# A change to a kernel

A Trainium2 kernel in Tile for eight cores. Each change is traced through the code before it is run; then its result is given, and at the end why.

## The inputs

From the reference program:

~~~python
kernel_name = 'mk_recurrent_d1_jaxref_r8_d59457'
~~~

The reference program's inputs, by name, type and shape, before any split over the cores:

~~~text
L0_attn_x: bfloat16 [4, 1024, 256]
L0_attn_l_q1: bfloat16 [8]
L0_attn_l_k1: bfloat16 [8]
L0_attn_l_q2: bfloat16 [8]
L0_attn_l_k2: bfloat16 [8]
L0_attn_wq: bfloat16 [512, 256]
L0_attn_wk: bfloat16 [512, 256]
L0_attn_wv: bfloat16 [256, 256]
L0_attn_wo: bfloat16 [256, 256]
L0_ffn_router_weight: bfloat16 [8, 256]
L0_ffn_router_bias: bfloat16 [8]
L0_ffn_gate_up_proj: bfloat16 [8, 256, 512]
L0_ffn_gate_up_proj_bias: bfloat16 [8, 512]
L0_ffn_down_proj: bfloat16 [8, 256, 256]
L0_ffn_down_proj_bias: bfloat16 [8, 256]
~~~

## The kernel

This version passes the check below. Lines that stand in the diff are not repeated here, as marked.

~~~python
# ... lines 1 to 4 stand in the diff
from concourse import mybir
from concourse.kernels.custom_comms.mesh import tile_mesh_allgather_device
BF = mybir.dt.bfloat16
F16 = mybir.dt.float16
F32 = mybir.dt.float32
I32 = mybir.dt.int32
ALU = mybir.AluOpType
AF = mybir.ActivationFunctionType
AX = mybir.AxisListType
L_INIT = 0.8 - 0.6 * math.exp(-0.3)
# ... lines 15 to 34 stand in the diff
    for _ in range(iters):
        nc.vector.scalar_tensor_tensor(a[:], y, -0.5, y, ALU.mult, ALU.mult)
        nc.vector.tensor_tensor(a[:], a[:], v, ALU.mult)
        nc.vector.scalar_tensor_tensor(y, a[:], 1.5, y, ALU.add, ALU.mult)
# ... lines 39 to 58 stand in the diff
        ps_sc = es.enter_context(tc.tile_pool(name="ps_sc", bufs=2, space=bass.MemoryType.PSUM))
        ps_1 = es.enter_context(tc.tile_pool(name="ps_1", bufs=1, space=bass.MemoryType.PSUM))
# ... lines 61 to 109 stand in the diff
                ps = sc_tile()
                pv = ps[:].bitcast(BF).rearrange("p a b -> p (a b)")
                for t in range(nt):
# ... lines 113 to 120 stand in the diff
        rstd = cp.tile([128, 8], F32, name="rstd")
# ... lines 122 to 130 stand in the diff
                V.bn_aggr(mv[:, j], st[:, j])
            V.tensor_scalar_add(ve[:, sl], mv[:, sl, 1], 1e-5)
            _rsqrt(nc, wk, rstd[:, sl], ve[:, sl], [128, 4], "ln", 3)
            for j in js:
                V.tensor_scalar(xn[:, j], xs[:, j], mv[:, j, 0:1], rstd[:, j:j + 1], ALU.subtract, ALU.mult)
            ps = sc_tile()
            pv = ps[:].bitcast(F16).rearrange("p a b -> p (a b)").rearrange("p (h c) -> p h c", h=2)
            for h in range(2):
# ... lines 139 to 250 stand in the diff
            for dst, off in ((G_, 0), (U_, 1)):
# ... lines 252 to 259 stand in the diff
            gl = wk.tile([128, 2, 256], F16, name="gl")
            V.scalar_tensor_tensor(gl[:], G_[:], 7.0, th[:], ALU.min, ALU.mult)
            uc = wk.tile([128, 2, 256], F16, name="uc")
            V.tensor_scalar(uc[:], U_[:], 8.0, -6.0, ALU.min, ALU.max)
            uw = wk.tile([128, 2, 256], F16, name="uw")
            G.tensor_tensor(uw[:], uc[:], W[:, e, 256 * c:256 * c + 256].unsqueeze(1).to_broadcast([128, 2, 256]), ALU.mult)
            ac = wk.tile([128, 2, 256], F16, name="ac")
            V.tensor_tensor(ac[:], uw[:], gl[:], ALU.mult)
            for tt in range(2):
                for m in range(2):
                    PE.matmul(psy[:, tt, :], ac[:, m, 128 * tt:128 * tt + 128], dw[:, e, m, :], start=(e == 0 and m == 0 and tt == 0), stop=False)
        def moe_end(c, psy):
            for tt in range(2):
                PE.matmul(psy[:, tt, :], wT[:, 256 * c + 128 * tt:256 * c + 128 * tt + 128], dnb2[:], start=False, stop=tt == 1)
            th = wk.tile([128, 2, 256], F32, name="sth")
# ... lines 275 to 287 stand in the diff
            Pr[m] = [cp.tile([128, 2, 256 * (m + 1)], BF, name=f"P{m}_{i}") for i in range(NR)]
# ... lines 289 to 295 stand in the diff
                P = P0[:, 2 * pr:2 * pr + 2, :]
            else:
                P = Pr[m][cnt[m] % NR]
                cnt[m] += 1
                P = P[:]
            order = [2 * m + 1, 2 * m] + list(range(2 * m))
            nb = (len(order) + 3) // 4
            for b in range(nb):
                blk = order[4 * b:4 * b + 4]
                ps = sc_tile()
                for i, j in enumerate(blk):
                    for r2 in range(2):
                        r = r0 + r2
                        lo = 64 if (j == 2 * m + 1 or m == 0) else 0
                        PE.matmul(ps[:, r2, 128 * i + lo:128 * i + 128], kT[32 * r:32 * r + 32, t, 128 * j:128 * j + 128],
# ... lines 311 to 351 stand in the diff
            ms = wk.tile([128, 64], F32, name="ms")
            V.tensor_reduce(ms[:], sq[:], AX.X, ALU.add)
            V.tensor_scalar(ms[:], ms[:], 0.25, 1e-6, ALU.mult, ALU.add)
            rr = wk.tile([128, 64], F32, name="rr")
            _rsqrt(nc, wk, rr[:], ms[:], [128, 64], "rms", 2)
            on = wk.tile([128, 64, 4], F16, name="on")
            V.tensor_tensor(on[:], omf.rearrange("p (g k) -> p g k", k=4), rr[:].unsqueeze(2).to_broadcast([128, 64, 4]), ALU.mult)
            pst = ps_1.tile([128, 8, 33], F32, name="psA", tag="psA")
            ptv = pst[:].rearrange("p a b -> p (a b)").bitcast(F16)
            onf = on[:].rearrange("p g k -> p (g k)")
            for h in range(2):
                PE.transpose(ptv[:, 128 * h:128 * h + 128], onf[:, 128 * h:128 * h + 128], id16[:])
            oT = wk.tile([128, 2, 128], F16, name="oT")
            V.tensor_copy(oT[:].rearrange("p a b -> p (a b)"), ptv[:, 0:256])
# ... lines 366 to 384 stand in the diff
~~~

## The check

Each version is built for the chip and then run in the instruction-level simulator with its race detector on. The run must end, and the outputs must be finite and agree with the reference within bounds. A version can fail by a data race, a semaphore race, a deadlock, NaN or inf, wrong values, a read of memory that it has not written, or a refusal by the build. The simulator fills memory that was never written with NaN and refuses most reads of bytes that still belong to an earlier tile. Tile gives a tile its slot at its first write; tiles of one tag take their slots in the order in which the code first writes them, while other ready work may be reordered; a deadlock over slots is found when the kernel is built.

## Change 1, to the kernel above

~~~diff
--- before.py
+++ after.py
@@ -1,4 +1,6 @@
 import math
+from contextlib import ExitStack
+import ml_dtypes
 import numpy as np
 import concourse.bass as bass
 import concourse.tile as tile
@@ -15,20 +17,21 @@
 SCALE = 1.0 / math.sqrt(32.0)
 T7 = math.tanh(0.851 * 7.0)
 RSQRT_MAGIC = 0x5F3759DF
+Y_LO, Y_HI = 1e-29, 1e32
 def input_shard_spec():
     return {"L0_attn_x": (("core_a", "core_b"), None, None)}
 def _consts():
     ident = np.eye(128, dtype=np.float32)
-    tris, nats = [], []
+    tris, nats, natf = [], [], []
     for par in (0, 1):
-        k = np.arange(128)
-        own = k < 64
-        kg = np.where(own, 2 * k + par, 2 * (k - 64) + 1 - par)
+        kg = np.arange(128)
         qg = 2 * np.arange(64) + par
         vis = kg[:, None] <= qg[None, :]
         tris.append(np.concatenate([vis, vis], 1).astype(np.float32))
         nats.append(np.concatenate([np.where(vis.T, 0.0, -1e30)] * 2, 0).astype(np.float32))
-    return ident, np.stack(tris), np.stack(nats)
+        vf = np.arange(256)[None, :] <= (2 * np.arange(128) + par)[:, None]
+        natf.append(np.where(vf, 0.0, -1e30).astype(np.float32))
+    return ident, np.stack(tris), np.stack(nats), np.stack(natf)
 def _rsqrt(nc, pool, y, v, shape, tag, iters):
     a = pool.tile(shape, F32, name=f"{tag}_a", tag=f"{tag}_a")
     nc.vector.tensor_scalar(y.bitcast(I32), v.bitcast(I32), -0.5, float(RSQRT_MAGIC), ALU.mult, ALU.add)
@@ -39,20 +42,14 @@
 def kernel(tc, ins, outs):
     nc = tc.nc
     V, A, G, PE, SP = nc.vector, nc.scalar, nc.gpsimd, nc.tensor, nc.sync
-    ident_np, tri_np, nat_np = _consts()
-    import ml_dtypes
+    ident_np, tri_np, nat_np, natf_np = _consts()
     bf = ml_dtypes.bfloat16
     c_ident = nc.inline_tensor(ident_np.astype(bf), name="c_ident")
     c_tri = nc.inline_tensor(tri_np.astype(bf), name="c_tri")
     c_nat = nc.inline_tensor(nat_np.astype(bf), name="c_nat")
-    sel_np = np.zeros((128, 8, 256), np.float32)
-    for e in range(8):
-        sel_np[e, e, :] = 1.0
-    c_sel = nc.inline_tensor(sel_np.astype(bf), name="c_sel")
-    par = nc.sync.partition_id() & 1
+    c_natf = nc.inline_tensor(natf_np.astype(bf), name="c_natf")
     x_in = ins["L0_attn_x"]
     out = outs[0]
-    from contextlib import ExitStack
     with ExitStack() as es:
         cp = es.enter_context(tc.tile_pool(name="cp", bufs=1))
         wk = es.enter_context(tc.tile_pool(name="wk", bufs=2))
@@ -61,49 +58,64 @@
         dp = es.enter_context(tc.tile_pool(name="dp", bufs=1, space=bass.MemoryType.DRAM))
         def sc_tile():
             return ps_sc.tile([128, 2, 512], F32, name="sc", tag="sc")
-        xv = x_in[0].rearrange("(j i two) d -> two i j d", j=8, two=2)
+        xv = x_in[0].rearrange("(j p) d -> p j d", p=128)
         xs = cp.tile([128, 8, 256], BF, name="xs")
-        SP.dma_start(xs[0:64, 0:4], xv[bass.ds(par, 1), :, 0:4].rearrange("o i j d -> (o i) j d"))
-        SP.dma_start(xs[64:128, 0:4], xv[bass.ds(1 - par, 1), :, 0:4].rearrange("o i j d -> (o i) j d"))
-        SP.dma_start(xs[0:64, 4:8], xv[bass.ds(par, 1), :, 4:8].rearrange("o i j d -> (o i) j d"))
-        SP.dma_start(xs[64:128, 4:8], xv[bass.ds(1 - par, 1), :, 4:8].rearrange("o i j d -> (o i) j d"))
+        for i in range(4):
+            SP.dma_start(xs[:, 2 * i:2 * i + 2], xv[:, 2 * i:2 * i + 2])
         ident = cp.tile([128, 128], BF, name="ident")
         A.dma_start(ident[:], c_ident[:, :])
         wq_n = cp.tile([128, 4, 256], BF, name="wq_n")
         wk_n = cp.tile([128, 4, 256], BF, name="wk_n")
         wv_n = cp.tile([128, 2, 256], BF, name="wv_n")
         wo_n = cp.tile([128, 2, 256], BF, name="wo_n")
+        A.dma_start(wq_n[:], ins["L0_attn_wq"].rearrange("(t p) d -> p t d", p=128))
         A.dma_start(wk_n[:], ins["L0_attn_wk"].rearrange("(t p) d -> p t d", p=128))
-        A.dma_start(wq_n[:], ins["L0_attn_wq"].rearrange("(t p) d -> p t d", p=128))
         A.dma_start(wv_n[:], ins["L0_attn_wv"].rearrange("(t p) d -> p t d", p=128))
+        parg = G.partition_id() & 1
+        par = SP.partition_id() & 1
+        nat = cp.tile([128, 128], BF, name="nat")
         tri = cp.tile([128, 128], BF, name="tri")
-        nat = cp.tile([128, 128], BF, name="nat")
         SP.dma_start(nat[:], c_nat[bass.ds(par, 1)].rearrange("o p c -> (o p) c"))
         SP.dma_start(tri[:], c_tri[bass.ds(par, 1)].rearrange("o p c -> (o p) c"))
         rw_n = cp.tile([8, 256], BF, name="rw_n")
         SP.dma_start(rw_n[:], ins["L0_ffn_router_weight"][:, :])
-        rb = cp.tile([128, 8], BF, name="rb")
-        SP.dma_start(rb[:], ins["L0_ffn_router_bias"][:].partition_broadcast(128))
-        lv = cp.tile([128, 4, 8], BF, name="lv")
-        for i, n in enumerate(["L0_attn_l_q1", "L0_attn_l_k1", "L0_attn_l_q2", "L0_attn_l_k2"]):
-            SP.dma_start(lv[:, i], ins[n][:].partition_broadcast(128))
-        A.dma_start(wo_n[:], ins["L0_attn_wo"].rearrange("(t p) d -> p t d", p=128))
-        sel = cp.tile([128, 8, 256], BF, name="sel")
-        SP.dma_start(sel[:], c_sel[:, :, :])
-        gub = cp.tile([128, 512], BF, name="gub")
-        G.memset(gub[:], 0.0)
-        SP.dma_start(gub[0:8, :], ins["L0_ffn_gate_up_proj_bias"][:, :])
-        dnb = cp.tile([8, 256], BF, name="dnb")
-        SP.dma_start(dnb[:], ins["L0_ffn_down_proj_bias"][:, :])
+        rb = cp.tile([8, 1], BF, name="rb")
+        SP.dma_start(rb[:], ins["L0_ffn_router_bias"][:].unsqueeze(1))
+        gu_in, dn_in = ins["L0_ffn_gate_up_proj"], ins["L0_ffn_down_proj"]
+        gw = cp.tile([128, 8, 2, 512], BF, name="gw")
+        gb = cp.tile([128, 8, 512], BF, name="gb")
+        dw = cp.tile([128, 8, 2, 256], BF, name="dw")
+        V.memset(gb[0:1, :, 0:512:2], 0.0)
+        V.memset(gb[0:1, :, 1:512:2], -1.0)
+        for e0 in (0, 2, 4, 6):
+            es_ = slice(e0, e0 + 2)
+            SP.dma_start(gb[1:128, es_], gu_in[e0:e0 + 2, 0, :].unsqueeze(0).to_broadcast([127, 2, 512]))
+            SP.dma_start(gw[0:1, es_, 0, :], ins["L0_ffn_gate_up_proj_bias"][e0:e0 + 2, :].unsqueeze(0))
+            SP.dma_start(gw[1:128, es_, 0], gu_in[e0:e0 + 2, 1:128].rearrange("e p c -> p e c"))
+            SP.dma_start(gw[:, es_, 1], gu_in[e0:e0 + 2, 128:256].rearrange("e p c -> p e c"))
+            SP.dma_start(dw[:, es_], dn_in[e0:e0 + 2].rearrange("e (h p) c -> p e h c", p=128))
+            if e0 == 0:
+                dnb = cp.tile([8, 256], BF, name="dnb")
+                SP.dma_start(dnb[:], ins["L0_ffn_down_proj_bias"][:, :])
+                lv = cp.tile([128, 4, 8], BF, name="lv")
+                for i, n in enumerate(["L0_attn_l_q1", "L0_attn_l_k1", "L0_attn_l_q2", "L0_attn_l_k2"]):
+                    SP.dma_start(lv[:, i], ins[n][:].partition_broadcast(128))
+            if e0 == 2:
+                SP.dma_start(wo_n[:], ins["L0_attn_wo"].rearrange("(t p) d -> p t d", p=128))
         xo = cp.tile([128, 4, 256], BF, name="xo")
         SP.dma_start(xo[:], x_in[0].rearrange("(m p two) d -> two p m d", m=4, two=2)[bass.ds(par, 1)].rearrange("o p m d -> (o p) m d"))
-        gw = cp.tile([128, 8, 2, 512], BF, name="gw")
-        dw = cp.tile([128, 8, 2, 256], BF, name="dw")
-        for e in range(8):
-            SP.dma_start(gw[:, e], ins["L0_ffn_gate_up_proj"][e].rearrange("(h p) c -> p h c", p=128))
-            SP.dma_start(dw[:, e], ins["L0_ffn_down_proj"][e].rearrange("(h p) c -> p h c", p=128))
+        natf = cp.tile([128, 256], BF, name="natf")
+        SP.dma_start(natf[:], c_natf[bass.ds(par, 1)].rearrange("o p c -> (o p) c"))
         id16 = cp.tile([128, 128], F16, name="id16")
         G.tensor_copy(id16[:], ident[:])
+        P0 = cp.tile([128, 16, 256], BF, name="P0")
+        vv = cp.tile([128, 8, 8, 33], F16, name="vv")
+        G.memset(vv[:, :, :, 32:33], 1.0)
+        onesc = cp.tile([128, 128], F32, name="onesc")
+        G.memset(onesc[:], -1.6 * SCALE / (128.0 * 8.0))
+        ones = cp.tile([128, 128], F32, name="ones")
+        G.memset(ones[:], 1.0)
+        G.memset(P0[:, :, 0:64], 0.0)
         def transpose_weight(src, nt, name, scale=None):
             dst = cp.tile([128, 2, nt * 128], F16 if scale else BF, name=name)
             for h in range(2):
@@ -113,8 +125,8 @@
                     PE.transpose(pv[:, t * 128:(t + 1) * 128], src[:, t, h * 128:(h + 1) * 128], ident[:])
                 A.activation(dst[:, h, :], pv[:, 0:nt * 128], AF.Copy, scale=scale or 1.0)
             return dst
+        wqT = transpose_weight(wq_n, 4, "wqT")
         wkT = transpose_weight(wk_n, 4, "wkT")
-        wqT = transpose_weight(wq_n, 4, "wqT")
         wvT = transpose_weight(wv_n, 2, "wvT")
         st = cp.tile([128, 8, 6], F32, name="st")
         mv = cp.tile([128, 8, 2], F32, name="mv")
@@ -122,9 +134,15 @@
         ve = cp.tile([128, 8], F32, name="ve")
         xn = cp.tile([128, 8, 256], F16, name="xn")
         xnT = cp.tile([128, 2, 8, 128], F16, name="xnT")
-        for half in range(2):
+        xoT = cp.tile([128, 2, 512], F16, name="xoT")
+        xoM = cp.tile([128, 2, 512], F16, name="xoM")
+        kT = cp.tile([128, 4, 1024], F16, name="kT")
+        qT = cp.tile([128, 4, 512], F16, name="qT")
+        def ln_half(half):
             js = range(4 * half, 4 * half + 4)
             sl = slice(4 * half, 4 * half + 4)
+            hs = slice(512 * half, 512 * half + 512)
+            os_ = slice(256 * half, 256 * half + 256)
             for j in js:
                 V.bn_stats(st[:, j], xs[:, j])
             for j in js:
@@ -139,112 +157,117 @@
                 for jj, j in enumerate(js):
                     PE.transpose(pv[:, h, jj * 128:(jj + 1) * 128], xn[:, j, h * 128:(h + 1) * 128], id16[:])
                 (V.tensor_copy if h else A.copy)(xnT[:, h, sl, :], pv[:, h, 0:512].rearrange("p (j c) -> p j c", j=4))
-        xoT = cp.tile([128, 2, 8, 64], F16, name="xoT")
-        for h in range(2):
-            G.tensor_copy(xoT[:, h], xnT[:, h, :, 0:64])
-        kT = cp.tile([128, 4, 1024], F16, name="kT")
-        qT = cp.tile([128, 4, 512], F16, name="qT")
-        vv = cp.tile([128, 8, 8, 33], F16, name="vv")
-        G.memset(vv[:, :, :, 32:33], 1.0)
-        for t in (0, 2, 1, 3):
-            ps = sc_tile()
-            for h in range(2):
-                PE.matmul(ps[:, 0, :], wqT[:, h, t * 128:(t + 1) * 128], xnT[:, h, :, 0:64], start=h == 0, stop=h == 1)
-            V.tensor_copy(qT[:, t, :], ps[:, 0, :])
-            ps = sc_tile()
-            for half in range(2):
+                G.tensor_copy(xoT[:, h, os_], xnT[:, h].rearrange("p j c -> p (j c)")[:, bass.ds(parg + 512 * half, 256, 2)])
+        def proj_half(half):
+            hs = slice(512 * half, 512 * half + 512)
+            os_ = slice(256 * half, 256 * half + 256)
+            psq = [ps_1.tile([128, 2, 256], F32, name=n, tag=n) for n in ("psG", "psU")]
+            for t in (0, 2, 1, 3):
                 for h in range(2):
-                    PE.matmul(ps[:, half, :], wkT[:, h, t * 128:(t + 1) * 128], xnT[:, h, 4 * half:4 * half + 4, :], start=h == 0, stop=h == 1)
-            A.copy(kT[:, t, :], ps[:].rearrange("p a b -> p (a b)"))
-        for jj in range(4):
-            ps = ps_1.tile([128, 2, 256], F32, name="psG", tag="psG")
-            for u in range(2):
-                for h in range(2):
-                    PE.matmul(ps[:, u, :], xnT[:, h, 2 * jj + u, :], wvT[:, h, :], start=h == 0, stop=h == 1)
-            V.tensor_copy(vv[:, 2 * jj:2 * jj + 2, :, 0:32], ps[:].rearrange("p u (h d) -> p u h d", h=8))
-        lp = cp.tile([128, 2, 8], F32, name="lp")
-        ls = cp.tile([128, 2], F32, name="ls")
-        le = cp.tile([128, 2], F32, name="le")
-        nlam = cp.tile([128, 1], F32, name="nlam")
-        V.tensor_tensor(lp[:], lv[:, 0:4:2], lv[:, 1:4:2], ALU.mult)
-        V.tensor_reduce(ls[:], lp[:], AX.X, ALU.add)
-        A.activation(le[:], ls[:], AF.Exp)
-        V.tensor_scalar(nlam[:], le[:, 1:2], le[:, 0:1], -L_INIT, ALU.subtract, ALU.add)
-        P0 = cp.tile([128, 16, 256], BF, name="P0")
-        G.memset(P0[:, :, 0:64], 0.0)
+                    PE.matmul(psq[t % 2][:, t // 2, :], wqT[:, h, t * 128:(t + 1) * 128], xoT[:, h, os_], start=h == 0, stop=h == 1)
+            for i in range(2):
+                ps = sc_tile()
+                for t2 in range(2):
+                    t = i + 2 * t2
+                    for h in range(2):
+                        PE.matmul(ps[:, t2, :], wkT[:, h, t * 128:(t + 1) * 128], xnT[:, h, 4 * half:4 * half + 4, :], start=h == 0, stop=h == 1)
+                V.tensor_copy(qT[:, i::2, os_], psq[i][:])
+                A.copy(kT[:, i::2, hs], ps[:])
+            for jj in range(2 * half, 2 * half + 2):
+                ps = ps_1.tile([128, 2, 256], F32, name="psY", tag="psY")
+                for u in range(2):
+                    for h in range(2):
+                        PE.matmul(ps[:, u, :], xnT[:, h, 2 * jj + u, :], wvT[:, h, :], start=h == 0, stop=h == 1)
+                V.tensor_copy(vv[:, 2 * jj:2 * jj + 2, :, 0:32], ps[:].rearrange("p u (h d) -> p u h d", h=8))
+        ln_half(0)
+        proj_half(0)
+        mx = cp.tile([128, 4, 2], F32, name="mx")
         sm = cp.tile([128, 4, 2, 128], F32, name="sm")
-        mx = cp.tile([128, 4, 2], F32, name="mx")
         pn = cp.tile([128, 4, 2, 128], BF, name="pn")
+        cb = cp.tile([128, 1], F32, name="cb")
+        pse = []
         for rp in range(2):
             ps = sc_tile()
+            pse.append(ps)
+            for r2 in range(2):
+                PE.matmul(ps[:, r2, 0:256], ident[:], nat[:].unsqueeze(1).to_broadcast([128, 2, 128]), start=True, stop=False)
             for u in range(2):
                 for c in range(2):
                     t = 2 * u + c
                     for r2 in range(2):
                         r = 2 * rp + r2
-                        PE.matmul(ps[64 * c:64 * c + 64, r2, u * 128:(u + 1) * 128], qT[32 * r:32 * r + 32, t, 0:64], kT[32 * r:32 * r + 32, t, 0:128], start=True, stop=True, tile_position=(32 * r, 64 * c))
-            V.tensor_tensor(sm[:, 2 * rp:2 * rp + 2], ps[:, :, 0:256].rearrange("p r (u k) -> p r u k", u=2),
-                            nat[:].unsqueeze(1).unsqueeze(1).to_broadcast([128, 2, 2, 128]), ALU.add)
-        V.tensor_reduce(mx[:], sm[:], AX.X, ALU.max)
-        V.tensor_tensor(sm[:], sm[:], mx[:].unsqueeze(3).to_broadcast([128, 4, 2, 128]), ALU.subtract)
-        A.activation(pn[:], sm[:], AF.Exp, scale=SCALE)
-        psb = sc_tile()
-        pb = psb[:].bitcast(BF).rearrange("p a b -> p (a b)").rearrange("p (g c q) -> p g c q", g=16, c=2)
-        for r in range(4):
-            for u in range(2):
-                PE.transpose(pb[:, 2 * r + u].rearrange("p c q -> p (c q)"), pn[:, r, u, :], ident[:])
-        for c in range(2):
-            V.tensor_copy(P0[:, :, 128:192].rearrange("p (u c r) q -> p c r u q", u=2, c=2)[:, c], pb[:, 0:8, c, :].rearrange("p (r u) q -> p r u q", u=2))
-        onesc = cp.tile([128, 128], F32, name="onesc")
-        G.memset(onesc[:], -1.6 * SCALE / (128.0 * 8.0))
+                        PE.matmul(ps[64 * c:64 * c + 64, r2, u * 128:(u + 1) * 128], qT[32 * r:32 * r + 32, t, 0:64], kT[32 * r:32 * r + 32, t, 0:128], start=False, stop=u == 1, tile_position=(32 * r, 64 * c))
+            V.tensor_reduce(mx[:, 2 * rp:2 * rp + 2], ps[:, :, 0:256].rearrange("p r (u k) -> p r u k", u=2), AX.X, ALU.max)
         mxs = cp.tile([128, 1], F32, name="mxs")
         V.tensor_reduce(mxs[:], mx[:], AX.XY, ALU.add)
         psc = ps_1.tile([128, 512], F32, name="psU", tag="psU")
         PE.matmul(psc[:, 0:1], onesc[:], mxs[:], start=True, stop=True)
-        cb = cp.tile([128, 1], F32, name="cb")
         V.tensor_copy(cb[:], psc[:, 0:1])
-        rwT = cp.tile([128, 2, 8], BF, name="rwT")
-        psr = ps_1.tile([128, 512], F32, name="psU", tag="psU")
-        prv = psr[:].bitcast(BF)
-        for h in range(2):
-            PE.transpose(prv[:, 8 * h:8 * h + 8], rw_n[:, h * 128:(h + 1) * 128], ident[0:8, 0:8])
-        V.tensor_copy(rwT[:], prv[:, 0:16].rearrange("p (h e) -> p h e", h=2))
-        psr = ps_1.tile([128, 512], F32, name="psU", tag="psU")
-        for m in range(4):
+        for rp in range(2):
+            V.tensor_tensor(sm[:, 2 * rp:2 * rp + 2], pse[rp][:, :, 0:256].rearrange("p r (u k) -> p r u k", u=2),
+                            mx[:, 2 * rp:2 * rp + 2].unsqueeze(3).to_broadcast([128, 2, 2, 128]), ALU.subtract)
+        def first_rows():
+            A.activation(pn[:], sm[:], AF.Exp, scale=SCALE)
+            psb = sc_tile()
+            pb = psb[:].bitcast(BF).rearrange("p a b -> p (a b)").rearrange("p (g c q) -> p g c q", g=16, c=2)
+            for r in range(4):
+                for u in range(2):
+                    PE.transpose(pb[:, 2 * r + u].rearrange("p c q -> p (c q)"), pn[:, r, u, :], ident[:])
+            for c in range(2):
+                V.tensor_copy(P0[:, :, 128:192].rearrange("p (u c r) q -> p c r u q", u=2, c=2)[:, c], pb[:, 0:8, c, :].rearrange("p (r u) q -> p r u q", u=2))
+        gwm = cp.tile([128, 8, 2, 512], F16, name="gwm")
+        def moe_weights(e, eng):
+            eng.tensor_tensor(gwm[:, e], gw[:, e], gb[:, e].unsqueeze(1).to_broadcast([128, 2, 512]), ALU.subtract)
+        gate = cp.tile([128, 4, 256], F16, name="gate")
+        W = cp.tile([128, 8, 512], F16, name="W")
+        wT = cp.tile([8, 512], F16, name="wT")
+        dnb2 = cp.tile([8, 256], BF, name="dnb2")
+        rwT = cp.tile([128, 2, 8], F16, name="rwT")
+        wd = dp.tile([8, 512], F16, name="wd")
+        def router_weights():
+            rwm = cp.tile([8, 256], F16, name="rwm")
+            rwf = cp.tile([8, 1], F32, name="rwf")
+            G.tensor_copy(rwf[:], rw_n[:, 0:1])
+            G.tensor_scalar(rwm[:], rw_n[:], rwf[:], None, ALU.subtract)
+            G.tensor_copy(rwm[:, 0:1], rb[:])
+            psr = ps_1.tile([128, 512], F32, name="psU", tag="psU")
+            prv = psr[:].bitcast(F16)
             for h in range(2):
-                PE.matmul(psr[:, 8 * m:8 * m + 8], xoT[:, h, 2 * m:2 * m + 2, :].rearrange("p j c -> p (j c)"), rwT[:, h, :], start=h == 0, stop=h == 1)
-        lg = cp.tile([128, 4, 8], F32, name="lg")
-        V.tensor_tensor(lg[:], psr[:, 0:32].rearrange("p (m e) -> p m e", m=4), rb[:].unsqueeze(1).to_broadcast([128, 4, 8]), ALU.add)
-        t8 = cp.tile([128, 4, 8], F32, name="t8")
-        for m in range(4):
-            V.max(t8[:, m], lg[:, m])
-        wgt = cp.tile([128, 4, 8], F32, name="wgt")
-        msk = cp.tile([128, 4, 8], F32, name="msk")
-        V.tensor_tensor(wgt[:], lg[:], t8[:, :, 0:1].to_broadcast([128, 4, 8]), ALU.subtract)
-        V.tensor_tensor(msk[:], lg[:], t8[:, :, 1:2].to_broadcast([128, 4, 8]), ALU.is_ge)
-        A.activation(wgt[:], wgt[:], AF.Exp)
-        V.tensor_tensor(wgt[:], wgt[:], msk[:], ALU.mult)
-        wsum = cp.tile([128, 4], F32, name="wsum")
-        V.tensor_reduce(wsum[:], wgt[:], AX.X, ALU.add)
-        V.reciprocal(wsum[:], wsum[:])
-        wg16 = cp.tile([128, 4, 8], F16, name="wg16")
-        V.tensor_scalar(wsum[:], wsum[:], 0.5, None, ALU.mult)
-        V.tensor_tensor(wg16[:], wgt[:], wsum[:].unsqueeze(2).to_broadcast([128, 4, 8]), ALU.mult)
-        psr = ps_1.tile([128, 512], F32, name="psU", tag="psU")
-        prv = psr[:].bitcast(F16)
-        for m in range(4):
-            PE.transpose(prv[0:8, m * 128:(m + 1) * 128], wg16[:, m], id16[:])
-        wT = cp.tile([8, 512], F16, name="wT")
-        V.tensor_copy(wT[:], prv[0:8, 0:512])
-        wd = dp.tile([8, 512], F16, name="wd")
-        SP.dma_start(wd[:], wT[:])
-        W = cp.tile([128, 8, 512], F16, name="W")
-        SP.dma_start(W[:], wd[:].unsqueeze(0).to_broadcast([128, 8, 512]))
-        dnb2 = cp.tile([8, 256], BF, name="dnb2")
-        V.tensor_scalar(dnb2[:], dnb[:], 2.0, None, ALU.mult)
-        V.tensor_scalar(gub[0:8, 1:512:2], gub[0:8, 1:512:2], 1.0, None, ALU.add)
-        woT = transpose_weight(wo_n, 2, "woT", scale=0.5 * (1.0 - L_INIT))
-        gate = cp.tile([128, 4, 256], F32, name="gate")
+                PE.transpose(prv[:, 8 * h:8 * h + 8], rwm[:, h * 128:(h + 1) * 128], id16[0:8, 0:8])
+            V.tensor_copy(rwT[:], prv[:, 0:16].rearrange("p (h e) -> p h e", h=2))
+            V.tensor_scalar(dnb2[:], dnb[:], 2.0, None, ALU.mult)
+        def router(half):
+            os_ = slice(256 * half, 256 * half + 256)
+            G.tensor_copy(xoM[:, :, os_], xoT[:, :, os_])
+            G.memset(xoM[0:1, 0, os_], 1.0)
+            psr = ps_1.tile([128, 512], F32, name="psU", tag="psU")
+            for m in range(2):
+                for h in range(2):
+                    PE.matmul(psr[:, 8 * m:8 * m + 8], xoM[:, h, 256 * half + 128 * m:256 * half + 128 * m + 128], rwT[:, h, :], start=h == 0, stop=h == 1)
+            lg = wk.tile([128, 2, 8], F32, name="lg")
+            V.tensor_copy(lg[:], psr[:, 0:16].rearrange("p (m e) -> p m e", m=2))
+            t8 = wk.tile([128, 2, 8], F32, name="t8")
+            for m in range(2):
+                V.max(t8[:, m], lg[:, m])
+            wgt = wk.tile([128, 2, 8], F32, name="wgt")
+            msk = wk.tile([128, 2, 8], F32, name="msk")
+            V.tensor_tensor(wgt[:], lg[:], t8[:, :, 0:1].to_broadcast([128, 2, 8]), ALU.subtract)
+            V.tensor_tensor(msk[:], lg[:], t8[:, :, 1:2].to_broadcast([128, 2, 8]), ALU.is_ge)
+            A.activation(wgt[:], wgt[:], AF.Exp)
+            V.tensor_tensor(wgt[:], wgt[:], msk[:], ALU.mult)
+            wsum = wk.tile([128, 2], F32, name="wsum")
+            V.tensor_reduce(wsum[:], wgt[:], AX.X, ALU.add)
+            V.tensor_scalar(wsum[:], wsum[:], 2.0, None, ALU.mult)
+            V.reciprocal(wsum[:], wsum[:])
+            wg16 = wk.tile([128, 2, 8], F16, name="wg16")
+            V.tensor_tensor(wg16[:], wgt[:], wsum[:].unsqueeze(2).to_broadcast([128, 2, 8]), ALU.mult)
+            psr = ps_1.tile([128, 512], F32, name="psU", tag="psU")
+            prv = psr[:].bitcast(F16)
+            for m in range(2):
+                PE.transpose(prv[0:8, m * 128:(m + 1) * 128], wg16[:, m], id16[:])
+            V.tensor_copy(wT[:, os_], prv[0:8, 0:256])
+            SP.dma_start(wd[:, os_], wT[:, os_])
+            SP.dma_start(W[:, :, os_], wd[:, os_].unsqueeze(0).to_broadcast([128, 8, 256]))
         def moe_round(c, e, psy):
             G_ = ps_1.tile([128, 2, 256], F32, name="psG", tag="psG")
             U_ = ps_1.tile([128, 2, 256], F32, name="psU", tag="psU")
@@ -252,8 +275,7 @@
                 for m in range(2):
                     cols = bass.ds(256 * m + off, 128, 2)
                     for h in range(2):
-                        PE.matmul(dst[:, m, :], gw[:, e, h, cols], xnT[:, h, 4 * c:4 * c + 4, 0:64], start=h == 0, stop=False)
-                    PE.matmul(dst[:, m, :], gub[:, cols], sel[:, e, :], start=False, stop=True)
+                        PE.matmul(dst[:, m, :], gwm[:, e, h, cols], xoM[:, h, 256 * c:256 * c + 256], start=h == 0, stop=h == 1)
             th = wk.tile([128, 2, 256], F16, name="th")
             A.activation(th[:], G_[:], AF.Tanh, scale=0.851)
             V.tensor_scalar(th[:], th[:], T7, 1.0, ALU.min, ALU.add)
@@ -275,13 +297,13 @@
             A.activation(th[:], psy[:], AF.Tanh, scale=0.5)
             V.scalar_tensor_tensor(gate[:, 2 * c:2 * c + 2], th[:], 1.0, psy[:], ALU.add, ALU.mult)
         def moe_gen():
-            for c in (1, 0):
+            for c in (0, 1):
                 psy = ps_1.tile([128, 2, 256], F32, name="psY", tag="psY")
                 for e in range(8):
                     moe_round(c, e, psy)
+                    if e == 7:
+                        moe_end(c, psy)
                     yield
-                moe_end(c, psy)
-                yield
         NR = 4
         Pr = {}
         for m in (1, 2, 3):
@@ -289,7 +311,6 @@
             for tl in Pr[m]:
                 G.memset(tl[:, :, 0:64], 0.0)
         cnt = {1: 0, 2: 0, 3: 0}
-        o1 = {}
         def pair_scores(m, pr):
             t, r0 = pr // 2, 2 * (pr % 2)
             if m == 0:
@@ -311,41 +332,46 @@
                                   qT[32 * r:32 * r + 32, t, 128 * m + lo:128 * m + 128], start=True, stop=True, tile_position=(32 * r, 0))
                 if m == 0:
                     A.activation(P.rearrange("p r (b x) -> p r b x", b=2)[:, :, :, 64:128], ps[:, :, 0:256].rearrange("p r (b x) -> p r b x", b=2)[:, :, :, 64:128], AF.Exp, bias=cb[:], scale=SCALE)
-                    G.tensor_tensor(P[:, :, 64:128], P[:, :, 64:128], tri[:, 0:64].unsqueeze(1).to_broadcast([128, 2, 64]), ALU.min if False else ALU.mult)
+                    V.tensor_tensor(P[:, :, 64:128], P[:, :, 64:128], tri[:, 0:64].unsqueeze(1).to_broadcast([128, 2, 64]), ALU.mult)
                 else:
                     lo = 64 if b == 0 else 0
                     n = 128 * len(blk)
                     A.activation(P[:, :, 512 * b + lo:512 * b + n], ps[:, :, lo:n], AF.Exp, bias=cb[:], scale=SCALE)
                     if b == 0:
-                        G.tensor_tensor(P[:, :, 64:192], P[:, :, 64:192], tri[:].unsqueeze(1).to_broadcast([128, 2, 128]), ALU.mult)
+                        V.tensor_tensor(P[:, :, 64:192], P[:, :, 64:192], tri[:].unsqueeze(1).to_broadcast([128, 2, 128]), ALU.mult)
             return P, order
         def pair_av(av, P, order, pr):
             for r2 in range(2):
                 hv = (2 * pr + r2) % 8
                 for i, j in enumerate(order):
                     PE.matmul(av[:, hv, :], P[:, r2, 128 * i:128 * i + 128], vv[:, j, hv, :], start=i == 0, stop=i == len(order) - 1)
-        send = cp.tile([128, 4, 256], BF, name="send")
-        every = cp.tile([128, 4, 8, 256], BF, name="every")
-        ov = out.rearrange("b (m p two) d -> m p b two d", m=4, two=2)
-        def attn_tile(m):
-            om = None
-            for half in range(2):
-                av = ps_1.tile([128, 8, 33], F32, name="psA", tag="psA")
-                for pp in range(4):
-                    pr = 4 * half + pp
-                    P, order = pair_scores(m, pr)
-                    pair_av(av, P, order, pr)
-                    yield
-                rs = wk.tile([128, 8], F32, name="rs")
-                V.reciprocal(rs[:], av[:, :, 32])
-                if half == 0:
-                    om = wk.tile([128, 8, 32], F32, name="om")
-                    V.tensor_tensor(om[:], av[:, :, 0:32], rs[:].unsqueeze(2).to_broadcast([128, 8, 32]), ALU.mult)
-                else:
-                    V.tensor_scalar(rs[:], rs[:], nlam[:], None, ALU.mult)
-                    o2 = wk.tile([128, 8, 32], F32, name="o2")
-                    V.tensor_tensor(o2[:], av[:, :, 0:32], rs[:].unsqueeze(2).to_broadcast([128, 8, 32]), ALU.mult)
-                    V.tensor_tensor(om[:], om[:], o2[:], ALU.add)
+        satt = cp.tile([128, 4, 256], F16, name="satt")
+        Y = cp.tile([128, 4, 2, 8], F32, name="Y")
+        nlam = cp.tile([128, 1], F32, name="nlam")
+        late = {}
+        def lam():
+            lp = cp.tile([128, 2, 8], F32, name="lp")
+            ls = cp.tile([128, 2], F32, name="ls")
+            le = cp.tile([128, 2], F32, name="le")
+            V.tensor_tensor(lp[:], lv[:, 0:4:2], lv[:, 1:4:2], ALU.mult)
+            V.tensor_reduce(ls[:], lp[:], AX.X, ALU.add)
+            A.activation(le[:], ls[:], AF.Exp)
+            V.tensor_scalar(nlam[:], le[:, 1:2], le[:, 0:1], -L_INIT, ALU.subtract, ALU.add)
+            late["woT"] = transpose_weight(wo_n, 2, "woT", scale=0.5 * (1.0 - L_INIT))
+        def half_out(m, half, av, om):
+            V.tensor_copy(Y[:, m, half], av[:, :, 32])
+            rs = wk.tile([128, 8], F32, name="rs")
+            V.reciprocal(rs[:], Y[:, m, half])
+            if half == 0:
+                om = wk.tile([128, 8, 32], F32, name="om")
+                V.tensor_tensor(om[:], av[:, :, 0:32], rs[:].unsqueeze(2).to_broadcast([128, 8, 32]), ALU.mult)
+            else:
+                V.tensor_scalar(rs[:], rs[:], nlam[:], None, ALU.mult)
+                o2 = wk.tile([128, 8, 32], F32, name="o2")
+                V.tensor_tensor(o2[:], av[:, :, 0:32], rs[:].unsqueeze(2).to_broadcast([128, 8, 32]), ALU.mult)
+                V.tensor_tensor(om[:], om[:], o2[:], ALU.add)
+            return om
+        def attn_out(m, om):
             sq = wk.tile([128, 64, 4], F32, name="sq")
             omf = om[:].rearrange("p h d -> p (h d)")
             G.tensor_tensor(sq[:].rearrange("p g k -> p (g k)"), omf, omf, ALU.mult)
@@ -366,19 +392,100 @@
             pss = ps_1.tile([128, 8, 33], F32, name="psA", tag="psA")
             psv = pss[:].rearrange("p a b -> p (a b)")[:, 0:256]
             for h in range(2):
-                PE.matmul(psv, oT[:, h, :], woT[:, h, :], start=h == 0, stop=h == 1)
-            tmp = wk.tile([128, 256], F32, name="tmp")
-            V.tensor_tensor(tmp[:], psv, gate[:, m, :], ALU.mult)
+                PE.matmul(psv, oT[:, h, :], late["woT"][:, h, :], start=h == 0, stop=h == 1)
+            V.tensor_copy(satt[:, m, :], psv)
+        def attn_tile(m):
+            om = None
+            for half in range(2):
+                av = ps_1.tile([128, 8, 33], F32, name="psA", tag="psA")
+                for pp in range(4):
+                    pr = 4 * half + pp
+                    P, order = pair_scores(m, pr)
+                    pair_av(av, P, order, pr)
+                    yield
+                om = half_out(m, half, av, om)
+            attn_out(m, om)
+        def attn_tile_exact(m):
+            om = None
+            nb = 2 * m + 2
+            for half in range(2):
+                av = ps_1.tile([128, 8, 33], F32, name="psA", tag="psA")
+                for hv in range(8):
+                    g = 8 * half + hv
+                    t, r = g // 4, g % 4
+                    ps = sc_tile()
+                    pf = ps[:].rearrange("p a b -> p (a b)")
+                    for j in range(nb):
+                        PE.matmul(pf[:, 128 * j:128 * j + 128], qT[32 * r:32 * r + 32, t, 128 * m:128 * m + 128],
+                                  kT[32 * r:32 * r + 32, t, 128 * j:128 * j + 128], start=True, stop=True, tile_position=(32 * r, 0))
+                    fs = wk.tile([128, 1024], F32, name="fs")
+                    if m:
+                        V.tensor_copy(fs[:, 0:256 * m], pf[:, 0:256 * m])
+                    V.tensor_tensor(fs[:, 256 * m:256 * m + 256], pf[:, 256 * m:256 * m + 256], natf[:], ALU.add)
+                    fm = wk.tile([128, 1], F32, name="fm")
+                    V.tensor_reduce(fm[:], fs[:, 0:128 * nb], AX.X, ALU.max)
+                    V.tensor_scalar(fs[:, 0:128 * nb], fs[:, 0:128 * nb], fm[:], None, ALU.subtract)
+                    fp = wk.tile([128, 1024], BF, name="fp")
+                    A.activation(fp[:, 0:128 * nb], fs[:, 0:128 * nb], AF.Exp, scale=SCALE)
+                    pst = sc_tile()
+                    ptb = pst[:].bitcast(BF).rearrange("p a b -> p (a b)")
+                    for j in range(nb):
+                        PE.transpose(ptb[:, 128 * j:128 * j + 128], fp[:, 128 * j:128 * j + 128], ident[:])
+                    ft = wk.tile([128, 1024], BF, name="ft")
+                    V.tensor_copy(ft[:, 0:128 * nb], ptb[:, 0:128 * nb])
+                    for j in range(nb):
+                        PE.matmul(av[:, hv, :], ft[:, 128 * j:128 * j + 128], vv[:, j, hv, :], start=j == 0, stop=j == nb - 1)
+                om = half_out(m, half, av, om)
+            attn_out(m, om)
+        send = cp.tile([128, 4, 256], BF, name="send")
+        every = cp.tile([128, 4, 8, 256], BF, name="every")
+        ov = out.rearrange("b (m p two) d -> m p b two d", m=4, two=2)
+        def finish(m):
+            tmp = wk.tile([128, 256], F16, name="tmp")
+            V.tensor_tensor(tmp[:], satt[:, m], gate[:, m], ALU.mult)
             V.tensor_tensor(send[:, m, :], tmp[:], xo[:, m, :], ALU.add)
             tile_mesh_allgather_device(tc, every[:, m], send[:, m, :], "R p f -> S p R f", replica_groups=[list(range(8))])
             SP.dma_start(ov[m], every[:, m].rearrange("p (b two) d -> p b two d", two=2))
+        def guard():
+            ok = cp.tile([128, 64], F32, name="ok")
+            okn = cp.tile([128, 1], F32, name="okn")
+            flag = cp.tile([1, 1], I32, name="flag")
+            Yf = Y[:].rearrange("p m u h -> p (m u h)")
+            V.tensor_scalar(ok[:], Yf, Y_LO, None, ALU.is_ge)
+            V.scalar_tensor_tensor(ok[:], Yf, Y_HI, ok[:], ALU.is_le, ALU.mult)
+            V.tensor_reduce(okn[:], ok[:], AX.X, ALU.add)
+            psf = ps_1.tile([128, 8, 33], F32, name="psA", tag="psA")
+            PE.matmul(psf[0:1, 0, 0:1], okn[:], ones[:, 0:1], start=True, stop=True)
+            V.tensor_copy(flag[:], psf[0:1, 0, 0:1])
+            cnt_ok = nc.values_load(flag[0:1, 0:1], min_val=0, max_val=8192)
+            with tc.If(cnt_ok < 8192, preferred_fallthrough_block=False):
+                for m in range(4):
+                    attn_tile_exact(m)
         moe = moe_gen()
-        for m in (3, 2, 1, 0):
+        state = {"w": 0.0, "r": 0}
+        def advance(w):
+            state["w"] += w
+            while state["r"] < 13 and state["w"] >= state["r"] * (180.0 / 13) + 10:
+                next(moe)
+                state["r"] += 1
+        router_weights()
+        router(0)
+        first_rows()
+        ln_half(1)
+        for e in range(8):
+            moe_weights(e, V if e < 2 else G)
+        tiles = (1, 0, 2, 3)
+        for m in tiles:
             for i, _ in enumerate(attn_tile(m)):
-                if m >= 2:
-                    next(moe, None)
-                    if i % 4 == 3:
-                        next(moe, None)
-            if m == 2:
-                for _ in moe:
-                    pass
+                if m == 1 and i == 1:
+                    proj_half(1)
+                if m == 1 and i == 2:
+                    lam()
+                if m == 1 and i == 5:
+                    router(1)
+                advance(2 * m + 3)
+        guard()
+        for _ in moe:
+            pass
+        for m in range(4):
+            finish(m)
~~~

### Trace

1. Hunks, in order.
   - Imports, `Y_LO`/`Y_HI`; `_consts` gets natural key order and `natf`.
   - `xs` is loaded in natural order; `sel` and `gub` go; `rb` becomes [8, 1]; `gb` and `natf` are added; `gw` row 0 takes the bias.
   - `P0`, `vv`, `onesc` and `ones` move up. `ln_half` and `proj_half` replace the projections (tags psG, psU, psY, sc).
   - The mask of the first rows moves into PSUM through `ident`. `gwm`, `xoM`, `router_weights` and `router(half)` are new.
   - `moe_round` reads `gwm` and `xoM`; chunks run 0, 1.
   - `satt`, `Y`, `half_out`, `attn_tile_exact` (wk tiles `fs`, `fm`, `fp`, `ft`), `guard` with `tc.If`, and `finish` are new.

2. Key order. `kg = np.arange(128)` and `qg = 2 * np.arange(64) + par` match the new `xv` layout "(j p) d". In `pair_scores`, columns 64:192 hold block 2m+1 for queries 64..127 and block 2m for queries 0..63, so the doubled `vis` fits both. For m = 0, `tri[:, 0:64]` covers block 1.

3. `xoT` slice: `bass.ds(parg + 512 * half, 256, 2)`, last index 1 + 512 + 510 = 1023 of 1024. `parg` comes from `G.partition_id()` and is used by a G instruction; `par` comes from SP and is used by SP DMAs. In bounds.

4. Does the mask by matmul accumulate properly? `PE.matmul(ps[:, r2, 0:256], ident[:], nat..., start=True, stop=False)` clears that bank and writes 128 partitions x 256 columns. Each later `start=False` matmul then adds on set bits. The Trainium skill's PSUM page gives exactly this: add where the bit is set, with `last_mm` having no effect. Columns 0:128 end with stop=False, which therefore does not change their sums.

5. Can slots deadlock?
   - `pse` holds both sc slots until the two `sm` subtractions. Between them only psU (`psc`) is taken, after `qT[:, i::2, os_]` has read `psq`. No cycle.
   - psY: the MoE holds psY through eight rounds, and `proj_half(1)` also uses psY. Tile m = 1 adds 5 per step: after i = 0, w = 5 < 10. At i = 1 `proj_half(1)` is emitted before `advance`, which then reaches 10 and starts round 0. The projection comes first.
   - Later, r = 8 needs w >= 120.8, well after `router(1)` at i = 5 of the first tile. All four tiles give 40 + 24 + 56 + 72 = 192.
   - Inside `tc.If`, `attn_tile_exact` takes sc and psA, not the psY that stays open.
   - PSUM: sc 2 x 2 banks, plus psA, psG, psU, psY = 8 banks. This just fits.

6. Are new reads written? `P0` columns 0:64 by memset, 128:192 by `first_rows`, 64:128 and 192:256 by the Exp. `xoM` half 0 by `router(0)`. `gb` row 0 by two memsets, rows 1..127 by DMA. `late["woT"]` is set at i = 2 of tile 1, before `attn_out`. `wT` and `W` are written by halves. Nothing is read unwritten.

7. Value of the folded MoE weights. LN output sums to 0 over d, so w_d may be replaced with w_d - w_0, and the row d = 0 becomes free for the bias.
   - h = 0, partition 0: bias - 0 for gate columns, bias + 1 for up columns. Correct.
   - h = 0, partitions 1..127: w_d - w_0. Correct.
   - h = 1, partition 0 is d = 128, loaded by `gw[:, es_, 1]` from `128:256`. The operand `gb[:, e].unsqueeze(1).to_broadcast([128, 2, 512])` has no h axis, so this row also subtracts 0 or -1.
   - Result: w_128 for gate and w_128 + 1 for up, where w_128 - w_0 is needed.
   - `G.memset(xoM[0:1, 0, os_], 1.0)` changes h = 0 only, so xoM[0, 1] stays x_128. The up value is off by x_128 * (1 + w_0), with x_128 of order 1. No printed line removes it. A finite numerical error, then; its effect on the output depends on weight scales and bounds that are not printed.

8. Router fold: `rwm` is indexed by d along the free axis and subtracts `rw_n[:, 0:1]` everywhere, then column 0 takes `rb`. d = 128 is right there, which sharpens the contrast with step 7.

9. SBUF space, since growth is large (`gwm` 16 KiB, `gb` 8 KiB, exact-path tiles 8 KiB x 2). Bytes per partition in `cp` (bufs=1):
   - `xs` to `rb`: 11552. `gw`, `gb`, `dw`: 32768. `dnb`, `lv`, `xo`, `natf`, `id16`: 3392.
   - `P0` 8192, `vv` 4224, `onesc` and `ones` 1024, three transposed weights 5120, LN statistics 320.
   - `xn`, `xnT` 8192; `xoT`, `xoM` 4096; `kT`, `qT` 12288; `sm`, `pn`, `mx`, `cb`, `mxs` 6240.
   - `gwm` 16384; `gate`, `W`, `wT`, `dnb2` 11776; router weights 576.
   - `Pr`: 4 x (2048 + 3072 + 4096) = 36864.
   - `satt`, `Y`, lambda tiles, `woT`: 3488. `send` 2048, `every` 16384, guard tiles 320.
   - Total 185248.

10. `wk` (bufs=2), one copy: MoE tiles 7168, `ln_a` 32, attention tiles 5408, router tiles 320, `fs` 4096, `fp` 2048, `ft` 2048, `fm` 32: 21152. Two copies: 42304. Sum with step 9: 227552 bytes, about 222.2 KiB.

11. Limit: the Trainium skill's SBUF page gives 224 KiB active and about 208 KiB usable once the 16 KiB descriptor scratch is taken, i.e. 212992 bytes. The total is over by 14560 bytes. Without the scratch it would fit by 1824 bytes. Could tiles share space? Each has its own name, and both pools stay open in one `ExitStack`. Merging `th` with `sth` would save only 2048 bytes. The old version lacks `gb`, `gwm`, `xoM`, `satt`, `fs`, `fp` and `ft`, roughly 184 KiB, so its passing agrees with a 208 KiB limit.

12. Ranking: the space overrun is met while building, before any value is computed. The d = 128 row is second and would give finite wrong values if the budget were nearer 224 KiB. The forecast is a refusal by the build for lack of SBUF, with wrong values as the alternative.

Verdict before the run: the build refuses it (chance of passing: 13 in 100).

### Result

The version was refused by the build.

~~~text
ValueError: Not enough space for pool "wk" with 41.3125 kb per partition, max_allocated=0 in MemoryType.SB. There was 26.9375 kb per partition left
Pool allocated at kernel.py:68
~~~

## Trying a fix

Steps 9 to 11 found it: "wk" needs 41.3125 kb, 26.9375 remain, so 14.375 kb are missing. `gwm` duplicates `gw`, which nothing else reads; sharing its bytes frees 16 kb and keeps every path. Step 7's wrong row 128 is mended too: h = 1 subtracts first.

~~~diff
--- before.py
+++ after.py
@@ -86,9 +86,7 @@
         gb = cp.tile([128, 8, 512], BF, name="gb")
         dw = cp.tile([128, 8, 2, 256], BF, name="dw")
-        V.memset(gb[0:1, :, 0:512:2], 0.0)
-        V.memset(gb[0:1, :, 1:512:2], -1.0)
         for e0 in (0, 2, 4, 6):
             es_ = slice(e0, e0 + 2)
-            SP.dma_start(gb[1:128, es_], gu_in[e0:e0 + 2, 0, :].unsqueeze(0).to_broadcast([127, 2, 512]))
+            SP.dma_start(gb[:, es_], gu_in[e0:e0 + 2, 0, :].unsqueeze(0).to_broadcast([128, 2, 512]))
             SP.dma_start(gw[0:1, es_, 0, :], ins["L0_ffn_gate_up_proj_bias"][e0:e0 + 2, :].unsqueeze(0))
             SP.dma_start(gw[1:128, es_, 0], gu_in[e0:e0 + 2, 1:128].rearrange("e p c -> p e c"))
@@ -216,7 +214,10 @@
             for c in range(2):
                 V.tensor_copy(P0[:, :, 128:192].rearrange("p (u c r) q -> p c r u q", u=2, c=2)[:, c], pb[:, 0:8, c, :].rearrange("p (r u) q -> p r u q", u=2))
-        gwm = cp.tile([128, 8, 2, 512], F16, name="gwm")
+        gwm = gw[:].bitcast(F16)
         def moe_weights(e, eng):
-            eng.tensor_tensor(gwm[:, e], gw[:, e], gb[:, e].unsqueeze(1).to_broadcast([128, 2, 512]), ALU.subtract)
+            eng.tensor_tensor(gwm[:, e, 1], gw[:, e, 1], gb[:, e], ALU.subtract)
+            eng.memset(gb[0:1, e, 0:512:2], 0.0)
+            eng.memset(gb[0:1, e, 1:512:2], -1.0)
+            eng.tensor_tensor(gwm[:, e, 0], gw[:, e, 0], gb[:, e], ALU.subtract)
         gate = cp.tile([128, 4, 256], F16, name="gate")
         W = cp.tile([128, 8, 512], F16, name="W")
~~~

The space left grows to 42.9375 kb against 41.3125, a margin of 1.625 kb. Each subtraction reads and writes the same 2-byte elements, so the F16 view is safe in place. Partition 0 of `gb` holds w_0 for h = 1 and 0 or -1 for h = 0, which gives both halves their right value. The remaining risk lies in faults that the refusal hid: the `tc.If` arm, slot order, or the bounds on values. Chance of passing: 66 in 100.

The patched version passed the check.

The run confirms that the overrun is gone and that no other fault stops the patched version, which was not run on a chip. The patch cures the fault for the check. It gives up the separate raw copy in `gw`: each expert's weights are overwritten, and its h = 0 subtraction now waits for the h = 1 one. Only 1.625 kb stay free. The mend of the d = 128 row was not tested alone, so it is not proven.

## Why change 1 failed

The deciding rule is the builder's: `cp` and `wk` are open in one `ExitStack`, so their sizes add, and `bufs=2` doubles every tile of `wk`. The Trainium skill's SBUF page puts the usable space at about 208 KiB once the descriptor scratch is taken. Before the change, the matmuls read `gw` directly, and neither the folded copy nor the exact path's work tiles existed.

On a chip. The build refuses this version, so no program exists and nothing reaches a chip.

The trace in hindsight. The forecast was right. Step 11 decided it, on the sums of steps 9 and 10.

Two figures of step 11 are false. "The total is over by 14560 bytes": the message makes it 14720, since 27584 bytes were left and not 27744. No printed line explains the 160 bytes between them. "Without the scratch it would fit by 1824 bytes" is then 1664. The result shows that the descriptor scratch is not available to tiles. Step 1 is also wrong that `ones` moves up: the diff only adds it, and step 9 counts it, so no sum changes.

Step 11 asked whether tiles could share space but weighed only `th` with `sth`. `gw` and `gwm` have the same shape and element size, and `gw` is read only to make `gwm`, so one tile serves both.

Step 7's second fault, `gw` at d = 128 less 0 or -1 in place of w_0, was never run alone, so whether the bounds would have caught it stays open. The patched version does not have it: `gb[:, es_]` is filled on all 128 partitions, and its row 0 is set to 0 and -1 only after h = 1 has been subtracted.

To carry over. When a change adds whole-weight copies and a fallback path with its own work tiles, add up the largest tile of every tag per partition, times `bufs`, for all pools open together, against about 208 KiB and not 224 KiB.
